# A change to a kernel

A Trainium2 kernel in raw Bass. Each change is traced through the code before it is run; then its result is given, and at the end why.

## The kernel

This version passes the check below. Parts that the changes do not touch are left out, as marked.

~~~python
from contextlib import ExitStack
import numpy as np
import concourse.bass as bass
from concourse import mybir
ALU = mybir.AluOpType
ACT = mybir.ActivationFunctionType
F32 = mybir.dt.float32
I32 = mybir.dt.int32
U32 = mybir.dt.uint32
F32R = mybir.dt.float32r
BF16 = mybir.dt.bfloat16
F16 = mybir.dt.float16
AX = mybir.AxisListType.X
P = 128
D = 512
KC = D // P
H = 16
LK = 12544
WIN = 9
TB = 8
NB = P // TB
WK = WIN * TB
FF = 1408
FM = FF // P
DI = 1024
DC = DI // P
# ... lines 27 to 41 stand in the diff
             kb=36736, s=42496, pT=32128, ocT=34176, ohT=38784)
L0A_W = dict(proj=21888, qkv=23936, ao=30080, inp=32128, xp=40320, dt=41600, out=42624, rows=46720)
L0A_T = dict(hT=16896, qkT=17408, v=18432, p=18944, pT=19968, cT=20992, ao=16896,
             u=17408, sz=18456, uc=19480, dl=20504, ud=21528, Bb=22552, Cb=24600, dA=26648,
# ... lines 46 to 54 stand in the diff
MOE_W = dict(ring=25344, router=41344, sg=41472, su=43520, sd=45568, eb=47616)
MOE_T = dict(msk=12288, big=13376, sm=15424, eg=16000, hh=16512, hT=17024, sgt=17536)
BIG = 48768
SLOT = 3072
SLOTS = 4
# ... lines 60 to 62 left out
        self.sem, self.names, self.n = sem, names, 0
        self.at = {name: i + 1 for i, name in enumerate(names)}
        assert len(self.at) == len(names)
    def done(self, name):
        assert self.names[self.n] == name, (self.names[self.n], name)
        self.n += 1
        return self.sem, 1
    def __getitem__(self, name):
        return self.sem, self.at[name]
PE_STEPS = [
# ... lines 73 to 79 stand in the diff
    "qn0 qa0 g1 g3 g5 g7 kb P0 PT0 oc oh0",
    "P1 wr0 z2 cs2 wr1 wr2 y_exp2 eA2 Bb2 Cb2 wt0 wt1 dA0 dA1 dA2 dA3 dA4 dA5 dA6 dA7 wt2",
    "e3",
    "wqT4",
    "qn5 kn5 v5 P5a P5b PT5 o5",
    "rt6 sg6"]
DVE_STEPS = [
    "idx xn0 xT0 qc0 qn0 qr0 qa0 g0 g2 g4 g6 g8 kc kr krT kb sub0 P0 PT0 oc oh0 x1",
# ... lines 88 to 94 stand in the diff
def build(nc, A, out):
    with ExitStack() as st:
        def sb(name, shape, dt=F32):
            return st.enter_context(nc.sbuf_tensor(name, shape, dt))
        def sem(name):
            return st.enter_context(nc.semaphore(name))
        big = sb("big", [P, BIG])
        base = nc.sbuf_base - 4 * BIG
# ... lines 103 to 116 stand in the diff
        cst = sb("cst", [P, 721])
        ones = sb("ones", [P, P])
        cols = sb("cols", [P, 204])
        sc = sb("sc", [P, 128])
# ... lines 121 to 126 left out
        pk = st.enter_context(nc.psum_tensor("pk", [P, 8, 512], F32))
        ident = cst[:, 0:128]
        ropeT = cst[:, 128:256]
        before = cst[:, 256:384]
# ... lines 131 to 134 left out
        def R(off, *shape, rows=P):
            n = 1
            for s in shape:
                n *= s
            v = big[0:rows, off:off + n]
            if len(shape) == 1:
                return v
            names = "abcd"[:len(shape)]
# ... lines 143 to 151 stand in the diff
        pool_s = Steps(sem("pool_steps"), POOL_STEPS)
# ... lines 153 to 157 left out
        gathered = sem("gathered")
        gathered2 = sem("gathered2")
        loads = {n: sem("ld_" + n) for n in (
# ... lines 161 to 186 stand in the diff
        hT_done = sem("expert_h_turned")
        hTc_done = sem("expert_hT_copied")
        dn_done = sem("expert_down_done")
        L = loads
        block = st.enter_context(nc.Block())
        @block.sync
        def _(sp):
            def load(dst, name, group):
                sp.dma_start(dst, A[name]).then_inc(L[group], 16)
            load(xres[:, :], "x", "x")
            load(cst[:, :], "cst", "cst")
            sp.dma_start(seg_i[:, 0:1], A["seg"].rearrange("a t -> t a")).then_inc(L["seg"], 16)
            sp.dma_start(seg_i[:, 1:1 + P], A["seg"].broadcast_to([P, P])).then_inc(L["seg"], 16)
# ... lines 200 to 213 left out
            sp.wait_ge(*dve_s["x1"])
            sp.dma_start(R(w["rows"], 4 * D), A["rows0"].broadcast_to([P, 4 * D])).then_inc(L["rows0"], 16)
# ... lines 216 to 222 left out
            sp.wait_ge(*dve_s["x2"])
            w = L1X_W
            load(R(w["wq"], 2048), "wq", "l1x_w")
# ... lines 226 to 248 stand in the diff
            load(R(w["kbv"], 2048), "kbv", "l1a_k")
            load(R(w["wo"], 8192), "wo5", "l1a_o")
            w = MOE_W
            load(R(w["router"], 128), "router", "shared")
# ... lines 253 to 255 left out
            sp.dma_start(R(w["eb"], NE), A["ebias"].broadcast_to([P, NE])).then_inc(L["shared"], 16)
            sp.wait_ge(*pe_s["qp5"])
            GU = 2 * 2 * P * KC
            moe = A["moe"]
            for s in range(SLOTS):
                sp.dma_start(R(MOE_W["ring"] + s * SLOT, GU), moe[s, :, 0:GU]).then_inc(L[f"gate_up{s}"], 16)
                sp.dma_start(R(MOE_W["ring"] + s * SLOT + GU, SLOT - GU), moe[s, :, GU:SLOT]).then_inc(L[f"down{s}"], 16)
            sp.wait_ge(*dve_s["x5"])
            sp.dma_start(R(MOE_T["msk"], 1088), A["moec"].broadcast_to([P, 1088])).then_inc(L["shared"], 16)
            with sp.Fori(1, NE // SLOTS) as i:
                for s in range(SLOTS):
                    weights = moe[bass.ds(i * SLOTS + s, 1)].rearrange("a p n -> (a p) n")
# ... lines 268 to 275 left out
        def _(pool):
# ... lines 277 to 297 left out
            for c in range(DC):
# ... lines 299 to 304 left out
                nc.gpsimd.tensor_tensor(R(t["dB"] + (c % 2) * 2048, NS, P),
                                        ud[:, c, :].unsqueeze(1).broadcast_to([P, NS, P]), Bb,
# ... lines 307 to 354 stand in the diff
        @block.tensor
        def _(pe):
            mm = nc.tensor.matmul
            def turn(dst, src, n=P):
                return nc.tensor.transpose(dst, src, ident[0:n, 0:n])
            def turn_x(k, bank, src=xn, name=None):
                pe.wait_ge(*dve_s[f"xn{k}"])
                for c in range(KC):
                    m = turn(pk[:, bank, c * P:(c + 1) * P], src[:, c * P:(c + 1) * P])
                m.then_inc(*pe_s.done(f"xT{k}"))
            def project_T(bank, w, x, cols_, kcs, m0=0):
                for m_ in range(cols_):
                    for c in range(kcs):
                        m = mm(pk[:, bank + m_ // 4, (m_ % 4) * P:(m_ % 4 + 1) * P],
                               w[:, c, (m0 + m_) * P:(m0 + m_ + 1) * P], x[:, c, :],
                               start=(c == 0), stop=(c == kcs - 1))
                return m
            def project(bank, w, x, n, kcs, n0=0, start=True, stop=True):
                for c in range(kcs):
                    m = mm(pk[:, bank, 0:n], x[:, c, :], w[:, c, n0:n0 + n],
                           start=(start and c == 0), stop=(stop and c == kcs - 1),
                           skip_group_check=not (start and stop))
                return m
# ... lines 378 to 502 left out
            pT = R(t["pT"], 8, P)
# ... lines 504 to 555 left out
            project_T(0, R(w["w1"], KC, FF), xT, FM, KC).then_inc(*pe_s.done("x13"))
            project_T(3, R(w["w2"], KC, FF), xT, FM, KC).then_inc(*pe_s.done("x23"))
            pe.wait_ge(*dve_s["h3"])
            pe.wait_ge(*act_s["wt2"])
            project(6, R(w["w3"], FM, D), R(t["h"], FM, P), D, FM).then_inc(*pe_s.done("y3"))
            w, t = L1X_W, L1X_T
            pe.wait_ge(*dve_s["wq4"])
            wq, wp = R(w["wq"], KC, D), R(w["wp"], KC, D)
            for c in range(KC):
                for m_ in range(KC):
                    m = turn(pk[:, c, m_ * P:(m_ + 1) * P], wq[:, m_, c * P:(c + 1) * P])
            m.then_inc(*pe_s.done("wqT4"))
            pe.wait_ge(*dve_s["x3"])
            for c in range(KC):
# ... lines 570 to 696 stand in the diff
            pe.wait_ge(L["l1a_q"], 64)
            project(1, R(w["qa"], KC, 384), xT, 384, KC).then_inc(*pe_s.done("ql5"))
            project(2, R(w["kva"], KC, 256), xT, 256, KC).then_inc(*pe_s.done("ckv5"))
            pe.wait_ge(*dve_s["ql5"])
            ql = R(t["ql"], 3, P)
# ... lines 702 to 706 left out
            turn(pk[:, 4, P:2 * P], R(t["kpe"], P)).then_inc(*pe_s.done("kT5"))
            pe.wait_ge(*dve_s["kT5"])
            qlT = R(t["qlT"], 3, P)
            project_T(0, R(w["qbn"], 3, 2048), qlT, H, 3).then_inc(*pe_s.done("qn5"))
# ... lines 711 to 728 left out
            pr = R(t["p"], H, P)
# ... lines 730 to 736 left out
            v, pT = R(t["v"], H, P), R(t["kn"], H, P)
# ... lines 738 to 757 left out
            def turn_h(e, s):
                hh = R(t["hh"] + (s % 2) * 256, 2, P)
# ... lines 760 to 799 left out
        def _(act):
            def copy(dst, src):
                return nc.scalar.activation(dst, src, ACT.Copy)
# ... lines 803 to 832 left out
            def ternary_round(k, n):
                wk = R(FFN_W[n], 5632)
                nc.scalar.activation(wk, wk, ACT.Identity, scale=sc[:, 112 + k:113 + k],
                                     bias=sc[:, 116:117]).then_inc(*act_s.done(f"wr{k}"))
# ... lines 837 to 862 left out
            for c in range(DC):
# ... lines 864 to 868 left out
                for s in range(NS):
                    m = nc.scalar.activation(dA[:, s, :], dl[:, c, :], ACT.Exp,
                                             scale=cols[:, 76 + c * NS + s:77 + c * NS + s])
# ... lines 872 to 875 left out
            nc.scalar.activation(e[:, 0:1024], pk[:, 0:2, :], ACT.Sigmoid)
# ... lines 877 to 958 stand in the diff
            two("v5", t["v"], 4).then_inc(*act_s.done("v5"))
            for k, half in enumerate("ab"):
                act.wait_ge(*dve_s["sub5" + half])
                p5 = R(t["p"] + 1024 * k, 1024)
                nc.scalar.activation(p5, p5, ACT.Exp, scale=float(192.0 ** -0.5)).then_inc(*act_s.done("P5" + half))
# ... lines 964 to 992 left out
        def _(dve):
            V = nc.vector
            n_chain = [0]
            def link(ins):
                n_chain[0] += 1
                ins.then_inc(dve_chain, 1)
                dve.wait_ge(dve_chain, n_chain[0])
            def step(ins, name):
                ins.then_inc(*dve_s.done(name))
                dve.wait_ge(*dve_s[name])
# ... lines 1003 to 1016 left out
            def bc(ap, *shape):
                return ap.broadcast_to(list(shape))
# ... lines 1019 to 1122 left out
            step(V.tensor_copy(R(t["pT"], 2, 512), pk[:, 0:2, :]), "PT1")
# ... lines 1124 to 1229 left out
            wq, wp = R(L1X_W["wq"], KC, D), R(L1X_W["wp"], KC, D)
# ... lines 1231 to 1238 left out
            dve.wait_ge(L["l1x_kv"], 32)
# ... lines 1240 to 1362 stand in the diff
            link(V.bn_aggr(sc[:, 8:10], bn[:, :]))
# ... lines 1364 to 1367 left out
            dve.wait_ge(L["l1a_k"], 48)
            ql, ckv = R(t["ql"], 384), R(t["ckv"], 256)
# ... lines 1370 to 1381 left out
            step(V.scalar_tensor_tensor(out=ql, in0=ql, scalar=rstd[:, 6:7], in1=R(t["rows"], 384), op0=ALU.mult, op1=ALU.mult), "ql5")
            link(V.scalar_tensor_tensor(out=ckv[:, 0:P], in0=ckv[:, 0:P], scalar=rstd[:, 7:8], in1=R(t["rows"] + 384, P), op0=ALU.mult, op1=ALU.mult))
# ... lines 1384 to 1493 left out
def kernel(**inputs):
    import concourse.bacc as bacc
    from concourse.bass_utils import run_bass_kernel_spmd as run
    I = {k: np.asarray(v) for k, v in inputs.items()}
# ... lines 1498 to 1546 left out
    kb = I[p + "wkv_b"].reshape(P, H, 2 * P)
# ... lines 1548 to 1564 left out
    A = {k: nc.dram_tensor("in_" + k, v.shape, mybir.dt.from_np(v.dtype), kind="ExternalInput").ap() for k, v in a.items()}
# ... lines 1566 to 1569 left out
~~~

## The check

Each version is built for the chip and then run in the instruction-level simulator with its race detector on. The run must end, and the outputs must be finite and agree with the reference within bounds. A version can fail by a data race, a semaphore race, a deadlock, NaN or inf, wrong values, a read of memory that it has not written, or a refusal by the build. The simulator fills memory that was never written with NaN and refuses most reads of bytes that still belong to an earlier tile. The race detector takes semaphore waits and drains, with what follows from them, as order. Queue order serves between TensorE's matmuls and transposes, except in the row-tile case below; on another engine it does not order a compute instruction's write after an earlier compute instruction's read, whatever the distance. It also counts as data races, when nothing orders them, two engines on one PSUM bank and 32-partition quadrant, reads included; two matmuls from different row tiles of one tiling mode into one bank and quadrant; and two Pool instructions in which different Q7 cores both read or both write the same 16 partitions, the cores being counted from each operand's start partition. A wait on an engine's compute instruction covers its earlier compute instructions. Most reads of SBUF or PSUM bytes last written under another tensor's name are refused, padding included.

## Change 1, to the kernel above

~~~diff
--- before.py
+++ after.py
@@ -27,15 +27,13 @@
 NS = 16
 NE = 32
 CAP = 5
-TA, TBB = 4, 3
-STEP = (TA + TBB) * P
-STEPS = LK // STEP
-VW = 97
-VL = 65
+KB = 512
+BLOCKS = (LK + KB - 1) // KB
+KEYS = [min(KB, LK - b * KB) for b in range(BLOCKS)]
+TILES = [n // P for n in KEYS]
+NT = LK // P
 MAGIC = 12582912.0
 NEG = 1.0e30
-SPLITS = [[], [0, 1], [2, 3], [], [0], [1, 2], [3], []]
-SHIFT = 15
 L0X_W = dict(dq=0, uq=768, qr=4864, uk=8960, kr=11008, kvc=11136, uv=11648, wo=13696)
 L0X_T = dict(g=32128, gT=36736, g2=41344, qn=42496, qr=44544, qa=46592,
              kcT=768, kcb=8320, kr=1920, krT=3072, krm=4864, vm=6016, vneg=7168,
@@ -46,9 +44,10 @@
              dB=32128, h=36224, hc=38272)
 FFN_W = dict(w1=0, w2=5632, w3=11264)
 FFN_T = dict(t=16896, e=16896, h=18304)
-L1X_W = dict(raw_kv=33536, wq=42752, wp=44800, rows=46848, ctx=40704)
-L1X_T = dict(v=11264, vf=16696, p=17720, pT=21816, o=22840, m=24392, qf=11264, ql=11776)
-L1X_R = dict(k=0, qs=7168, qh=12288, wh=25344, wl=29440, chA=33536, clA=35584, chB=37632, clB=39168)
+L1X_W = dict(raw_kv=33536, wq=42752, wp=44800, rows=46848, raw=(19712, 21760))
+L1X_T = dict(wqT=8192, k=(0, 2048), v=(4096, 6144), kb=(8192, 10240), vb=(12288, 14336), p=(16384, 18432),
+             oT=20480, rec=20992, qT=23808, mx=41728)
+L1X_R = dict(wh=25344, wl=29440, ch=(33536, 35584), cl=(37632, 39680), mrow=24320, ones=24832, mh=24960)
 L1A_W = dict(qa=25344, qbn=26880, qbp=33024, kva=39168, kbk=0, kbv=2048, wo=4096)
 L1A_T = dict(ql=12288, qlT=12672, ckv=13056, kT=13312, kpe=13568, p=13696, qn=15744, qp=17792,
              kn=19840, v=21888, rows=23936)
@@ -73,7 +72,7 @@
     "xT0 q_latent0 q_nope0 q_rope0 q_abs0 g0 g1 g2 g3 g4 g5 g6 g7 g8 kc kr krT kb S0 PT0 oc oh0 y0",
     "xT1 h1 qk1 v1 S1 PT1 c1 ao1 xT2 u2 gam2 z2 dt2 bc2 dl2 B2 C2 ys0 ys1 ys2 ys3 ys4 ys5 ys6 ys7 y2",
     "xT3 x13 x23 y3",
-    "wqT4 wpT4 xT4 q4 oT4 y4",
+    "wqT4 wpT4 xT4 q4 m4 oq4 oT4 y4",
     "xT5 ql5 ckv5 qlT5 kT5 qn5 qp5 kn5 S5 v5 PT5 o5 y5",
     "xT6 rt6 sg6 su6 sd6 pos6"]
 ACT_STEPS = [
@@ -88,7 +87,7 @@
     "xn1 xT1 h1 qk1 v1 sub1 P1 PT1 c1 ao1 xn2 xT2 wsum2 gam2 u2 conv2 wc0 dtbc2 wc1 dlin2 sp2 delta2 ud2 Bb2 Cb2 "
     "hc0 hc1 hc2 hc3 hc4 hc5 hc6 hc7 y2s y2 wc2 x2",
     "xn3 xT3 wq4 h3 kv4 x3",
-    "wqT4 wpT4 xn4 xT4 q4 o4 oT4 x4",
+    "wqT4 wpT4 xn4 xT4 q4 xm4 m4 on4 o4 oT4 x4",
     "xn5 xT5 ql5 kpe5 kT5 qn5 qp5 kn5 sub5a sub5b v5 P5a P5b PT5 o5 x5",
     "xn6 xT6 sel6 sg6 x6"]
 POOL_STEPS = ["dB0 dB1 dB2 dB3 dB4 dB5 dB6 dB7"]
@@ -103,14 +102,13 @@
         def half_tensor(name, off, *shape):
             return nc.alloc_sbuf_tensor_at(name, [P, *shape], F32R, offset=base + 4 * off)
         r = L1X_R
-        k_stack = [half_tensor("k_stack_a", r["k"], 4, 2, TA * P),
-                   half_tensor("k_stack_b", r["k"] + 8 * TA * P, 4, 2, TBB * P)]
-        q_stack = half_tensor("q_stack", r["qs"], H, 2, P)
-        q_h = half_tensor("q_h", r["qh"], 4, P)
         wkv_h = half_tensor("wkv_h", r["wh"], KC, 2 * D)
         wkv_l = half_tensor("wkv_l", r["wl"], KC, 2 * D)
-        ctx_h = [half_tensor("ctx_h_a", r["chA"], KC, TA * P), half_tensor("ctx_h_b", r["chB"], KC, TBB * P)]
-        ctx_l = [half_tensor("ctx_l_a", r["clA"], KC, TA * P), half_tensor("ctx_l_b", r["clB"], KC, TBB * P)]
+        ctx_h = [half_tensor("ctx_h_a", r["ch"][0], KC, KB), half_tensor("ctx_h_b", r["ch"][1], KC, KB)]
+        ctx_l = [half_tensor("ctx_l_a", r["cl"][0], KC, KB), half_tensor("ctx_l_b", r["cl"][1], KC, KB)]
+        neg_max_rows = half_tensor("neg_max_rows", r["mrow"], 512)
+        ones_r = half_tensor("ones_r", r["ones"], P)
+        neg_max_h = half_tensor("neg_max_h", r["mh"], H)
         xres = sb("xres", [P, D])
         xn = sb("xn", [P, D])
         xT = sb("xT", [P, KC, P])
@@ -143,9 +141,16 @@
             return v.rearrange(f"p ({' '.join(names)}) -> p {' '.join(names)}",
                                **dict(zip(names, shape)))
         rows0 = R(L0A_W["rows"], 4 * D)
-        vs_parts = [R(L1X_T["v"], TA * H * VW // 2).bitcast(BF16).rearrange("p (a b c) -> p a b c", a=TA, b=H),
-                    R(L1X_T["v"] + TA * H * VW // 2, TBB * H * VW // 2).bitcast(BF16).rearrange("p (a b c) -> p a b c", a=TBB, b=H)]
-        pT_parts = R(L1X_T["pT"], 1024).bitcast(F16).rearrange("p (a b c d) -> p a b c d", a=2, b=2, c=4)
+        ctx_raw = [R(o, KC, KB) for o in L1X_W["raw"]]
+        k_new = [R(o, 4, KB) for o in L1X_T["k"]]
+        v_new = [R(o, 4, D) for o in L1X_T["v"]]
+        k_old = [R(o, 4, KB) for o in L1X_T["kb"]]
+        v_old = [R(o, 4, D) for o in L1X_T["vb"]]
+        p_T = [R(o, 4, 512) for o in L1X_T["p"]]
+        qT = R(L1X_T["qT"], 4, P)
+        peak = R(L1X_T["mx"], BLOCKS, H)
+        k_spill = nc.dram_tensor("k_spill", (BLOCKS, P, 4, KB), F32).ap()
+        v_spill = nc.dram_tensor("v_spill", (BLOCKS, P, 4, D), F32).ap()
         pe_s = Steps(sem("pe_steps"), PE_STEPS)
         act_s = Steps(sem("act_steps"), ACT_STEPS)
         dve_s = Steps(sem("dve_steps"), DVE_STEPS)
@@ -161,26 +166,31 @@
             "x cst seg l0x_a l0x_b l0x_c l0x_d l0x_o cols rows0 l0a_a l0a_b l0a_c l0a_d w1 w2 w3 l1x_w l1x_kv "
             "ctx l1a_q l1a_k l1a_o shared gate_up0 gate_up1 gate_up2 gate_up3 down0 down1 down2 down3").split()}
         stored = sem("stored")
-        s_done = sem("scores_done")
-        k_done = sem("k_projected")
-        k_copied = sem("k_copied")
-        k_upper = sem("k_upper_written")
-        v_done = sem("v_projected")
-        v_copied = sem("values_copied")
-        v_split = sem("v_split")
         ctx_upper = sem("ctx_upper_written")
         ctx_split = sem("ctx_split")
-        pool_chain = sem("pool_chain")
+        proj_done = sem("keys_values_projected")
+        proj_copied = sem("keys_values_copied")
+        k_spilled = sem("keys_spilled")
+        v_spilled = sem("values_spilled")
+        s_done = sem("scores_done")
+        max_done = sem("block_max_done")
+        k_back = sem("keys_loaded")
+        v_back = sem("values_loaded")
+        st_done = sem("turned_scores_done")
         exp_done = sem("weights_done")
-        negm_done = sem("max_done")
-        corr_done = sem("correction_done")
-        t_done = sem("weights_turned")
-        t_upper = sem("turned_upper_written")
-        t_copied = sem("turned_split")
         pv_done = sem("values_summed")
-        o_scaled = sem("sum_scaled")
-        o_done = sem("sum_taken")
-        loop_chain = sem("loop_chain")
+        first_q = [8 * b for b in range(BLOCKS)]
+        PROJECTED = first_q[-1] + 4 + TILES[-1]
+        def quanta(b):
+            order = []
+            for g in range(4):
+                order.append(("k", g))
+                if g < TILES[b]:
+                    order.append(("v", g))
+            return order
+        def copied_after(b, what, g):
+            return first_q[b] + quanta(b).index((what, g)) + 1
+        first_t = [4 * b for b in range(BLOCKS)]
         gu_done = sem("gate_up_done")
         eg_done = sem("expert_exp_done")
         h_done = sem("expert_h_done")
@@ -226,23 +236,43 @@
             load(R(w["wp"], 2048), "wp", "l1x_w")
             load(R(w["raw_kv"], 4096), "wkv", "l1x_kv")
             sp.dma_start(R(w["rows"], 1024), A["rows4"].broadcast_to([P, 1024])).then_inc(L["l1x_kv"], 16)
-            raw = R(w["ctx"], KC, TA * P)
-            def ctx_tile(start, tiles):
-                sp.dma_start(raw[:, :, 0:tiles * P], A["ctxT"][:, :, bass.ds(start, tiles * P)]).then_inc(L["ctx"], 16)
-            ctx_tile(0, TA)
-            sp.wait_ge(ctx_split, 4)
-            ctx_tile(TA * P, TBB)
-            with sp.Fori(1, STEPS) as i:
-                sp.wait_ge(ctx_split, i * 8)
-                ctx_tile(i * STEP, TA)
-                sp.wait_ge(ctx_split, i * 8 + 4)
-                ctx_tile(i * STEP + TA * P, TBB)
-            sp.wait_ge(k_done, 8 * (STEPS - 1) + 8)
+            def ctx_block(b):
+                sp.dma_start(ctx_raw[b % 2][:, :, 0:KEYS[b]], A["ctxT"][:, :, b * KB:b * KB + KEYS[b]]).then_inc(L["ctx"], 16)
+            def spill(b):
+                n, nt = KEYS[b], TILES[b]
+                sp.wait_ge(proj_copied, copied_after(b, "k", 3))
+                sp.dma_start(k_spill[b, :, :, 0:n], k_new[b % 2][:, :, 0:n]).then_inc(k_spilled, 16)
+                sp.wait_ge(proj_copied, copied_after(b, "v", nt - 1))
+                sp.dma_start(v_spill[b, :, 0:nt, :], v_new[b % 2][:, 0:nt, :]).then_inc(v_spilled, 16)
+            def fetch(b):
+                n, nt = KEYS[b], TILES[b]
+                if b < 2:
+                    sp.wait_ge(*dve_s["q4"])
+                else:
+                    sp.wait_ge(st_done, first_t[b - 1])
+                sp.wait_ge(k_spilled, 16 * (b + 1))
+                sp.dma_start(k_old[b % 2][:, :, 0:n], k_spill[b, :, :, 0:n]).then_inc(k_back, 16)
+                if b >= 2:
+                    sp.wait_ge(pv_done, first_t[b - 1])
+                sp.wait_ge(v_spilled, 16 * (b + 1))
+                sp.dma_start(v_old[b % 2][:, 0:nt, :], v_spill[b, :, 0:nt, :]).then_inc(v_back, 16)
+            ctx_block(0)
+            ctx_block(1)
+            for b in range(BLOCKS):
+                if b + 2 < BLOCKS:
+                    sp.wait_ge(ctx_split, b + 1)
+                    ctx_block(b + 2)
+                spill(b)
+            fetch(0)
+            fetch(1)
+            sp.wait_ge(proj_done, PROJECTED)
             w = L1A_W
             load(R(w["qa"], 1536), "qa5", "l1a_q")
             load(R(w["kva"], 1024), "kva", "l1a_q")
             load(R(w["qbn"], 6144), "qbn", "l1a_q")
             load(R(w["qbp"], 6144), "qbp", "l1a_q")
+            for b in range(2, BLOCKS):
+                fetch(b)
             sp.wait_ge(*dve_s["x4"])
             sp.dma_start(R(L1A_T["rows"], D), A["rows5"].broadcast_to([P, D])).then_inc(L["l1a_k"], 16)
             load(R(w["kbk"], 2048), "kbk", "l1a_k")
@@ -307,48 +337,11 @@
                                         ALU.mult).then_inc(*pool_s.done(f"dB{c}"))
             inverse_root(3, 3)
             inverse_root(4, 4)
-            raw = R(L1X_W["ctx"], KC, TA * P)
-            tiles = (TA, TBB)
-            vf = R(L1X_T["vf"], 2, 512)
-            def ctx_lower(half, c, before_):
-                n = tiles[half] * P
-                pool.wait_ge(ctx_upper, before_ + 1)
-                nc.gpsimd.tensor_tensor(ctx_l[half][:, c, :], raw[:, c, 0:n], ctx_h[half][:, c, :].bitcast(F32),
-                                        ALU.subtract).then_inc(ctx_split, 1)
-            def v_parts(half, kt, buf, before_):
-                one = ones[:, 0:32].unsqueeze(1).broadcast_to([P, H, 32])
-                v3 = vs_parts[half][:, kt, :, :]
-                x = vf[:, buf, :].rearrange("p (h d) -> p h d", h=H)
-                pool.wait_ge(v_copied, before_ + 1)
-                nc.gpsimd.tensor_tensor(v3[:, :, 0:32], x, one, ALU.mult).then_inc(pool_chain, 1)
-                pool.wait_ge(pool_chain, before_ * 3 + 1)
-                nc.gpsimd.tensor_tensor(x, x, v3[:, :, 0:32], ALU.subtract).then_inc(pool_chain, 1)
-                pool.wait_ge(pool_chain, before_ * 3 + 2)
-                nc.gpsimd.tensor_tensor(v3[:, :, 33:65], x, one, ALU.mult).then_inc(pool_chain, 1)
-                pool.wait_ge(pool_chain, before_ * 3 + 3)
-                nc.gpsimd.tensor_tensor(v3[:, :, 65:97], x, v3[:, :, 33:65], ALU.subtract).then_inc(v_split, 1)
-            for c in range(KC):
-                ctx_lower(0, c, c)
-            for c in range(KC):
-                ctx_lower(1, c, 4 + c)
-            pool.wait_ge(*dve_s["q4"])
-            for g in range(4):
-                v_parts(0, g, g % 2, g)
-            def unit(u, i, last=False):
-                half, g = u // 4, u % 4
-                nxt = 1 - half
-                if not last:
-                    for c in SPLITS[u]:
-                        ctx_lower(half, c, i * 8 + (8 + 4 * half + c))
-                if not (last and half == 1) and g < tiles[nxt]:
-                    v_parts(nxt, g, u % 2, i * 7 + (4 + u if u < 4 else 3 + u))
-            unit(0, 0)
-            with pool.Fori(0, STEPS - 1) as i:
-                for u in range(1, 8):
-                    unit(u, i)
-                unit(0, i + 1)
-            for u in range(1, 8):
-                unit(u, STEPS - 1, last=True)
+            for b in range(BLOCKS):
+                n = KEYS[b]
+                pool.wait_ge(ctx_upper, b + 1)
+                nc.gpsimd.tensor_tensor(ctx_l[b % 2][:, :, 0:n], ctx_raw[b % 2][:, :, 0:n],
+                                        ctx_h[b % 2][:, :, 0:n].bitcast(F32), ALU.subtract).then_inc(ctx_split, 1)
             inverse_root(5, 5)
             inverse_root(6, 6, 2)
             inverse_root(7, 8)
@@ -570,127 +563,109 @@
                 for m_ in range(KC):
                     m = turn(pk[:, 4 + c, m_ * P:(m_ + 1) * P], wp[:, m_, c * P:(c + 1) * P])
             m.then_inc(*pe_s.done("wpT4"))
+            def project_keys(b, g):
+                n = KEYS[b]
+                i = copied_after(b, "k", g) - 1
+                if i >= 4:
+                    pe.wait_ge(proj_copied, i - 3)
+                gs = slice(g * P, (g + 1) * P)
+                for c in range(KC):
+                    for j, (a, x) in enumerate(((wkv_h, ctx_h), (wkv_l, ctx_h), (wkv_h, ctx_l))):
+                        m = mm(pk[:, 4 + i % 4, 0:n], a[:, c, gs], x[b % 2][:, c, 0:n],
+                               start=(c == 0 and j == 0), stop=(c == KC - 1 and j == 2))
+                m.then_inc(proj_done, 1)
+            def project_values(b, kt):
+                i = copied_after(b, "v", kt) - 1
+                if i >= 4:
+                    pe.wait_ge(proj_copied, i - 3)
+                ks = slice(kt * P, (kt + 1) * P)
+                for c in range(KC):
+                    for j, (x, a) in enumerate(((ctx_h, wkv_h), (ctx_h, wkv_l), (ctx_l, wkv_h))):
+                        m = mm(pk[:, 4 + i % 4, :], x[b % 2][:, c, ks], a[:, c, D:2 * D],
+                               start=(c == 0 and j == 0), stop=(c == KC - 1 and j == 2))
+                m.then_inc(proj_done, 1)
+            def scores(b, g):
+                n = KEYS[b]
+                pe.wait_ge(proj_copied, copied_after(b, "k", g))
+                if 4 * b + g:
+                    pe.wait_ge(max_done, 4 * b + g)
+                for j in range(4):
+                    r = slice(32 * j, 32 * j + 32)
+                    m = mm(pk[:, j, 0:n], qT[r, g, :], k_new[b % 2][r, g, 0:n], start=True, stop=True)
+                m.then_inc(s_done, 1)
+            def turned_scores(T):
+                b, kt = T // 4, T % 4
+                if kt == 0:
+                    pe.wait_ge(k_back, 16 * (b + 1))
+                if T >= 2:
+                    pe.wait_ge(exp_done, 2 * T - 1)
+                for j in range(4):
+                    r = slice(32 * j, 32 * j + 32)
+                    mm(pk[:, (4 * T + j) % 6, :], ones_r[r, :], neg_max_rows[r, :], start=True, stop=False,
+                       skip_group_check=True)
+                for g in range(4):
+                    for j in range(4):
+                        r = slice(32 * j, 32 * j + 32)
+                        m = mm(pk[:, (4 * T + j) % 6, g * P:(g + 1) * P], k_old[b % 2][r, g, kt * P:(kt + 1) * P],
+                               qT[r, g, :], start=False, stop=(g == 3), skip_group_check=True)
+                m.then_inc(st_done, 1)
+            def weigh(T):
+                b, kt = T // 4, T % 4
+                if kt == 0:
+                    pe.wait_ge(v_back, 16 * (b + 1))
+                pe.wait_ge(exp_done, 2 * T + 2)
+                for g in range(4):
+                    for j in range(4):
+                        h = 4 * g + j
+                        mm(pk[32 * j:32 * j + 32, 6, g * P:(g + 1) * P], v_old[b % 2][:, kt, 32 * h:32 * h + 32],
+                           p_T[T % 2][:, j, g * P:(g + 1) * P], start=(T == 0 and g == 0), stop=(T == NT - 1),
+                           skip_group_check=True)
+                for j in range(4):
+                    m = mm(pk[32 * j:32 * j + 32, 7, :], ones[:, 0:32], p_T[T % 2][:, j, :], start=(T == 0),
+                           stop=(T == NT - 1), skip_group_check=True)
+                m.then_inc(pv_done, 1)
+            def quantum(b, what, g):
+                (project_keys if what == "k" else project_values)(b, g)
             pe.wait_ge(*dve_s["wqT4"])
             pe.wait_ge(*act_s["wqT4"])
+            pe.wait_ge(*dve_s["wpT4"])
+            pe.wait_ge(*dve_s["kv4"])
+            pe.wait_ge(ctx_split, 1)
+            for what, g in quanta(0):
+                quantum(0, what, g)
             turn_x(4, 0)
             pe.wait_ge(*dve_s["xT4"])
-            pe.wait_ge(*dve_s["wpT4"])
-            project_T(1, R(t["p"], KC, D), xT, 4, KC).then_inc(*pe_s.done("q4"))
-            pr = (R(t["p"], 4, 512), R(t["p"] + 2048, 4, 512))
-            tiles = (TA, TBB)
-            def k_part(half, g, chunks=range(KC), bank=4):
-                n = tiles[half] * P
-                gs = slice(g * P, (g + 1) * P)
-                for c in chunks:
-                    for j, (a, b) in enumerate(((wkv_h, ctx_h), (wkv_l, ctx_h), (wkv_h, ctx_l))):
-                        m = mm(pk[:, bank, 0:n], a[:, c, gs], b[half][:, c, :],
-                               start=(c == 0 and j == 0), stop=(c == KC - 1 and j == 2))
-                if c == KC - 1:
-                    m.then_inc(k_done, 1)
-            def v_part(half, kt, bank=4):
-                ks = slice(kt * P, (kt + 1) * P)
-                for c in range(KC):
-                    for j, (a, b) in enumerate(((ctx_h, wkv_h), (ctx_h, wkv_l), (ctx_l, wkv_h))):
-                        m = mm(pk[:, bank, :], a[half][:, c, ks], b[:, c, D:2 * D],
-                               start=(c == 0 and j == 0), stop=(c == KC - 1 and j == 2))
-                m.then_inc(v_done, 1)
-            pe.wait_ge(ctx_split, 4)
+            project_T(1, R(t["wqT"], KC, D), xT, 4, KC).then_inc(*pe_s.done("q4"))
+            pe.wait_ge(*dve_s["q4"])
+            for b in range(1, BLOCKS):
+                pe.wait_ge(ctx_split, b + 1)
+                for what, g in quanta(b):
+                    quantum(b, what, g)
+                    if what == "k":
+                        scores(b - 1, g)
             for g in range(4):
-                k_part(0, g, bank=4 + g)
-            pe.wait_ge(*dve_s["q4"])
-            for kt in range(4):
-                v_part(0, kt, bank=kt)
-            def next_keys(u, i, chunks):
-                if u == 0:
-                    pe.wait_ge(ctx_split, i * 8 + 8)
-                if u == 4:
-                    pe.wait_ge(ctx_split, i * 8 + 12)
-                pe.wait_ge(v_copied, i * 7 + (4 + u if u < 4 else 3 + u))
-                pe.wait_ge(k_copied, i * 8 + (u + 4))
-                k_part(1 - u // 4, u % 4, chunks)
-            def unit(u, i, first=False, last=False, prev=None):
-                n_ = i * 8 + u
-                half, g = u // 4, u % 4
-                nt = tiles[half]
-                turn_w, weigh, pt = values(*(prev or (u, i)))
-                nxt = 1 - half
-                project_next = not (last and half == 1)
-                if project_next and u != 4:
-                    next_keys(u, i, (0, 1))
-                if not first:
-                    pe.wait_ge(exp_done, n_)
-                    turn_w(0)
-                    turn_w(1)
-                if project_next and u != 4:
-                    k_part(nxt, g, (2, 3))
-                if last and u == 4:
-                    pe.wait_ge(k_copied, n_ + 4)
-                for hh in range(4):
-                    for j in range(2):
-                        m = mm(pk[:, hh, 0:nt * P], q_stack[:, 4 * g + hh, j, :], k_stack[half][:, g, hh // 2, :],
-                               start=(j == 0), stop=(j == 1))
-                m.then_inc(s_done, 1)
-                if not first:
-                    if u == 1:
-                        pe.wait_ge(v_split, i * 7 + 4)
-                    if u == 5:
-                        pe.wait_ge(v_split, i * 7 + 7)
-                    weigh(0)
-                    turn_w(2)
-                    weigh(1)
-                    if pt == 4:
-                        turn_w(3)
-                if u == 3 and not last:
-                    next_keys(4, i, range(KC))
-                if project_next and g < tiles[nxt]:
-                    pe.wait_ge(k_copied, n_ + 5)
-                    v_part(nxt, g)
-                if not first:
-                    for kt in range(2, pt):
-                        weigh(kt)
-            def values(u, i):
-                pu = (u - 1) % 8
-                half, g = pu // 4, pu % 4
-                n_ = i * 8 + (u - 1)
-                tb = i * 28 + (4 * (u - 1) if u <= 4 else 16 + 3 * (u - 5))
-                def turn_w(kt):
-                    for hh in range(4):
-                        m = turn(pk[:, 6 + kt % 2, hh * P:(hh + 1) * P], pr[pu % 2][:, hh, kt * P:(kt + 1) * P])
-                    m.then_inc(t_done, 1)
-                def weigh(kt):
-                    pe.wait_ge(t_copied, tb + kt + 1)
-                    if kt == 0:
-                        pe.wait_ge(o_done, n_ + 1)
-                    for hh in range(4):
-                        for j, cols_ in enumerate((VW, VL)):
-                            m = mm(pk[:, 5, hh * VW:hh * VW + cols_], pT_parts[:, kt % 2, j, hh, :],
-                                   vs_parts[half][:, kt, 4 * g + hh, 0:cols_],
-                                   start=(kt == 0 and hh == 0 and j == 0), stop=(kt == tiles[half] - 1),
-                                   skip_group_check=True)
-                    if kt == tiles[half] - 1:
-                        m.then_inc(pv_done, 1)
-                return turn_w, weigh, tiles[half]
-            unit(0, 0, first=True)
-            with pe.Fori(0, STEPS - 1) as i:
-                for u in range(1, 8):
-                    unit(u, i)
-                unit(0, i + 1, prev=(8, i))
-            for u in range(1, 8):
-                unit(u, STEPS - 1, last=True)
-            turn_w, weigh, pt = values(8, STEPS - 1)
-            pe.wait_ge(exp_done, 8 * STEPS)
-            turn_w(0)
-            turn_w(1)
-            weigh(0)
-            turn_w(2)
-            weigh(1)
-            weigh(2)
+                scores(BLOCKS - 1, g)
+            pe.wait_ge(*dve_s["xm4"])
+            pe.wait_ge(proj_copied, PROJECTED)
+            for g in range(4):
+                m = turn(pk[:, 4, g * P:(g + 1) * P], xn[:, g * P:(g + 1) * P])
+            m.then_inc(*pe_s.done("m4"))
+            pe.wait_ge(*dve_s["m4"])
+            turned_scores(0)
+            for T in range(NT):
+                if T + 1 < NT:
+                    turned_scores(T + 1)
+                weigh(T)
+            pe.wait_ge(*dve_s["on4"])
+            for g in range(4):
+                m = turn(pk[:, 0, g * P:(g + 1) * P], R(t["oT"], 4, P)[:, g, :])
+            m.then_inc(*pe_s.done("oq4"))
             pe.wait_ge(*dve_s["o4"])
             for c in range(KC):
-                m = turn(pk[:, 0, c * P:(c + 1) * P], xn[:, c * P:(c + 1) * P])
+                m = turn(pk[:, 1, c * P:(c + 1) * P], xn[:, c * P:(c + 1) * P])
             m.then_inc(*pe_s.done("oT4"))
             pe.wait_ge(*dve_s["oT4"])
-            project(1, R(w["wq"], KC, D), xT, D, KC).then_inc(*pe_s.done("y4"))
+            project(2, R(w["wq"], KC, D), xT, D, KC).then_inc(*pe_s.done("y4"))
             w, t = L1A_W, L1A_T
             turn_x(5, 0)
             pe.wait_ge(*dve_s["xT5"])
@@ -877,82 +852,48 @@
             nc.scalar.activation(e[:, 1024:FF], pk[:, 2, 0:384], ACT.Sigmoid).then_inc(*act_s.done("e3"))
             t = L1X_T
             act.wait_ge(*pe_s["wqT4"])
-            copy(R(t["p"], 4, 512)[:, 2:4], pk[:, 2:4, :]).then_inc(*act_s.done("wqT4"))
+            copy(R(t["wqT"], 4, 512)[:, 2:4], pk[:, 2:4, :]).then_inc(*act_s.done("wqT4"))
             scale = float(32.0 ** -0.5)
-            pr = (R(t["p"], 4, 512), R(t["p"] + 2048, 4, 512))
-            tiles = (TA, TBB)
-            M = R(t["m"], 5, 16)
-            raw = R(L1X_W["ctx"], KC, TA * P)
-            vf = R(t["vf"], 2, 512)
-            def ctx_high(half, c):
-                nc.scalar.activation(ctx_h[half][:, c, :], raw[:, c, 0:tiles[half] * P], ACT.Copy).then_inc(ctx_upper, 1)
-            def k_high(half, g, before_, bank=4):
-                n = tiles[half] * P
-                act.wait_ge(k_done, before_ + 1)
-                for tile, r in ((0, slice(0, 64)), (1, slice(64, 128))):
-                    m = nc.scalar.activation(k_stack[half][r, g, tile, :], pk[r, bank, 0:n], ACT.Identity,
-                                             bias=cols[r, 72 + g:73 + g])
-                    m.then_inc(k_upper, 1)
-            def v_copy(buf, before_, same_buffer=False, bank=4):
-                act.wait_ge(v_done, before_ + 1)
-                if not isinstance(before_, int) or before_ >= 2:
-                    act.wait_ge(v_split, before_ if same_buffer else before_ - 1)
-                copy(vf[:, buf, :], pk[:, bank, :]).then_inc(v_copied, 1)
-            def turned(u, i, kt):
-                pu = (u - 1) % 8
-                tb = i * 28 + (4 * (u - 1) if u <= 4 else 16 + 3 * (u - 5))
-                if kt < tiles[pu // 4]:
-                    act.wait_ge(t_done, tb + kt + 1)
-                    copy(pT_parts[:, kt % 2, 0, :, :].rearrange("p a b -> p (a b)"), pk[:, 6 + kt % 2, :]).then_inc(t_upper, 1)
-            def unit(u, i, first=False, last=False, prev=None):
-                n_ = i * 8 + u
-                half, g = u // 4, u % 4
-                n = tiles[half] * P
-                if not first:
-                    turned(*(prev or (u, i)), 0)
-                    turned(*(prev or (u, i)), 1)
-                if not (last and half == 1):
-                    k_high(1 - half, g, n_ + 4)
-                if not first:
-                    turned(*(prev or (u, i)), 2)
-                    turned(*(prev or (u, i)), 3)
-                act.wait_ge(negm_done, n_ + 1)
-                nc.scalar.activation(M[:, 3, 4 * g:4 * g + 4], M[:, 2, 4 * g:4 * g + 4], ACT.Exp,
-                                     scale=scale).then_inc(corr_done, 1)
-                for hh in range(4):
-                    if hh == 2 and not (last and half == 1) and g < tiles[1 - half]:
-                        v_copy(u % 2, i * 7 + (4 + u if u < 4 else 3 + u), same_buffer=(u == 4))
-                    m = nc.scalar.activation(pr[u % 2][:, hh, 0:n], pk[:, hh, 0:n], ACT.Exp,
-                                             bias=M[:, 1, 4 * g + hh:4 * g + hh + 1], scale=scale)
-                m.then_inc(exp_done, 1)
-                if not last:
-                    for c in SPLITS[u]:
-                        if c == 0:
-                            act.wait_ge(L["ctx"], i * 32 + (48 + 16 * half))
-                            act.wait_ge(v_done, i * 7 + (4 if half == 0 else 7))
-                            act.wait_ge(k_done, i * 8 + (4 if half == 0 else 8))
-                        ctx_high(half, c)
-            act.wait_ge(L["ctx"], 16)
+            def ctx_high(b):
+                n = KEYS[b]
+                act.wait_ge(L["ctx"], 16 * (b + 1))
+                if b >= 2:
+                    act.wait_ge(proj_done, first_q[b - 1])
+                nc.scalar.activation(ctx_h[b % 2][:, :, 0:n], ctx_raw[b % 2][:, :, 0:n], ACT.Copy).then_inc(ctx_upper, 1)
+            def take(b, what, g):
+                i = copied_after(b, what, g) - 1
+                act.wait_ge(proj_done, i + 1)
+                if what == "k":
+                    if b >= 2 and g == 0:
+                        act.wait_ge(k_spilled, 16 * (b - 1))
+                        act.wait_ge(s_done, 4 * (b - 1))
+                    n = KEYS[b]
+                    m = nc.scalar.activation(k_new[b % 2][:, g, 0:n], pk[:, 4 + i % 4, 0:n], ACT.Identity,
+                                             bias=cols[:, 72 + g:73 + g])
+                else:
+                    if b >= 2 and g == 0:
+                        act.wait_ge(v_spilled, 16 * (b - 1))
+                    m = copy(v_new[b % 2][:, g, :], pk[:, 4 + i % 4, :])
+                m.then_inc(proj_copied, 1)
+            def weights(T):
+                act.wait_ge(st_done, T + 1)
+                if T >= 2:
+                    act.wait_ge(pv_done, T - 1)
+                for half in range(2):
+                    b0 = (4 * T + 2 * half) % 6
+                    nc.scalar.activation(p_T[T % 2][:, 2 * half:2 * half + 2, :], pk[:, b0:b0 + 2, :], ACT.Exp,
+                                         scale=scale).then_inc(exp_done, 1)
             act.wait_ge(*dve_s["kv4"])
-            for c in range(KC):
-                ctx_high(0, c)
-            act.wait_ge(L["ctx"], 32)
-            for c in range(KC):
-                ctx_high(1, c)
             act.wait_ge(L["cols"], 16)
-            for g in range(4):
-                k_high(0, g, g, bank=4 + g)
-            for kt in range(4):
-                v_copy(kt % 2, kt, bank=kt)
-            unit(0, 0, first=True)
-            with act.Fori(0, STEPS - 1) as i:
-                for u in range(1, 8):
-                    unit(u, i)
-                unit(0, i + 1, prev=(8, i))
-            for u in range(1, 8):
-                unit(u, STEPS - 1, last=True)
-            for kt in range(4):
-                turned(8, STEPS - 1, kt)
+            ctx_high(0)
+            ctx_high(1)
+            for b in range(BLOCKS):
+                for i, (what, g) in enumerate(quanta(b)):
+                    take(b, what, g)
+                    if i == 1 and b >= 1 and b + 1 < BLOCKS:
+                        ctx_high(b + 1)
+            for T in range(NT):
+                weights(T)
             t = L1A_T
             two("qn5", t["qn"], 0).then_inc(*act_s.done("qn5"))
             two("kn5", t["kn"], 0).then_inc(*act_s.done("kn5"))
@@ -1240,123 +1181,47 @@
             raw_kv = R(L1X_W["raw_kv"], KC, 2 * D)
             link(V.tensor_copy(wkv_h[:, :, :], raw_kv))
             step(V.tensor_tensor(wkv_l[:, :, :], raw_kv, wkv_h[:, :, :].bitcast(F32), ALU.subtract), "kv4")
-            V.memset(q_stack[:, :, :, :].rearrange("p a b c -> p (a b c)").bitcast(F32), 0.0)
-            V.memset(R(L1X_T["o"], H * VW), 0.0)
             dve.wait_ge(*pe_s["y3"])
             step(V.tensor_tensor(xres[:, :], pk[:, 6, :], xres[:, :], ALU.add), "x3")
             w, t = L1X_W, L1X_T
             wq, wp = R(w["wq"], KC, D), R(w["wp"], KC, D)
             dve.wait_ge(*pe_s["wqT4"])
-            step(V.tensor_copy(R(t["p"], 2, 512), pk[:, 0:2, :]), "wqT4")
+            step(V.tensor_copy(R(t["wqT"], 2, 512), pk[:, 0:2, :]), "wqT4")
             dve.wait_ge(*pe_s["wpT4"])
             step(V.tensor_copy(R(w["wq"], 4, 512), pk[:, 4:8, :]), "wpT4")
             layernorm(4, xres[:, :], xn[:, :], None)
             fake_quant([xn[:, :]], 16, "xn4")
             copy_xT(4, 0)
             dve.wait_ge(*pe_s["q4"])
-            qf, ql = R(t["qf"], 4, P), R(t["ql"], 4, P)
-            link(V.tensor_tensor(qf, pk[:, 1, :].rearrange("p (m t) -> p m t", m=4),
-                                 bc(cols[:, 68:72].unsqueeze(2), P, 4, P), ALU.add))
-            link(V.tensor_copy(q_h[:, :, :], qf))
-            link(V.tensor_tensor(ql, qf, q_h[:, :, :].bitcast(F32), ALU.subtract))
-            for hh in range(4):
-                src = slice(32 * hh, 32 * hh + 32)
-                for r0 in (32 * (hh % 2), 64 + 32 * (hh % 2)):
-                    for j, x in enumerate((q_h[src, :, :].bitcast(F32), ql[src, :, :])):
-                        m = V.tensor_copy(q_stack[r0:r0 + 32, hh:H:4, j, :], x)
-            link(m)
-            for vp in vs_parts:
-                for kt in range(vp.shape[1]):
-                    m = V.memset(vp[:, kt, :, 32:33].rearrange("p a b -> p (a b)"), 1.0)
-            link(m)
-            M = R(t["m"], 5, 16)
-            V.memset(M[:, 4, :], 0.0).then_inc(o_done, 1)
-            step(V.memset(M[:, 0, :], -3.0e38), "q4")
-            O = R(t["o"], H, VW)
-            scale = float(32.0 ** -0.5)
-            tiles = (TA, TBB)
-            def k_low(half, g, before_, bank=4):
-                n = tiles[half] * P
-                for tile, src, dst in ((0, slice(0, 64), slice(64, 128)), (1, slice(64, 128), slice(0, 64))):
-                    dve.wait_ge(k_upper, before_ * 2 + (1 + tile))
-                    m = V.scalar_tensor_tensor(out=k_stack[half][dst, g, tile, :], in0=pk[src, bank, 0:n],
-                                               scalar=cols[src, 72 + g:73 + g],
-                                               in1=k_stack[half][src, g, tile, :].bitcast(F32),
-                                               op0=ALU.add, op1=ALU.subtract)
-                m.then_inc(k_copied, 1)
-            for g in range(4):
-                k_low(0, g, g, bank=4 + g)
-            def unit(u, i, last=False, first=False, prev=None):
-                n_ = i * 8 + u
-                half, g = u // 4, u % 4
-                n = tiles[half] * P
-                h4 = slice(4 * g, 4 * g + 4)
-                nxt = 1 - half
-                project_next = not (last and half == 1)
-                if not first:
-                    turned_low(*(prev or (u, i)), 0)
-                    turned_low(*(prev or (u, i)), 1)
-                if project_next:
-                    k_low(nxt, g, n_ + 4)
-                dve.wait_ge(s_done, n_ + 1)
-                V.tensor_reduce(M[:, 4, h4], pk[:, 0:4, 0:n], AX, ALU.max).then_inc(loop_chain, 1)
-                dve.wait_ge(loop_chain, n_ * 4 + 1)
-                V.tensor_tensor(M[:, 4, h4], M[:, 4, h4], M[:, 0, h4], ALU.max).then_inc(loop_chain, 1)
-                dve.wait_ge(loop_chain, n_ * 4 + 2)
-                V.tensor_tensor(M[:, 2, h4], M[:, 0, h4], M[:, 4, h4], ALU.subtract).then_inc(loop_chain, 1)
-                V.tensor_scalar(M[:, 1, h4], M[:, 4, h4], -scale, SHIFT * float(np.log(2.0)), ALU.mult,
-                                ALU.add).then_inc(negm_done, 1)
-                dve.wait_ge(loop_chain, n_ * 4 + 3)
-                V.tensor_copy(M[:, 0, h4], M[:, 4, h4]).then_inc(loop_chain, 1)
-                dve.wait_ge(loop_chain, n_ * 4 + 4)
-                if not first:
-                    turned_low(*(prev or (u, i)), 2)
-                    turned_low(*(prev or (u, i)), 3)
-                if not first:
-                    scale_sum(*(prev or (u, i)))
-                    take_sum(*(prev or (u, i)))
-            def turned_low(u, i, kt):
-                pu = (u - 1) % 8
-                tb = i * 28 + (4 * (u - 1) if u <= 4 else 16 + 3 * (u - 5))
-                if kt < tiles[pu // 4]:
-                    dve.wait_ge(t_upper, tb + kt + 1)
-                    V.tensor_tensor(pT_parts[:, kt % 2, 1, :, :].rearrange("p a b -> p (a b)"), pk[:, 6 + kt % 2, :],
-                                    pT_parts[:, kt % 2, 0, :, :].rearrange("p a b -> p (a b)"),
-                                    ALU.subtract).then_inc(t_copied, 1)
-            def scale_sum(u, i):
-                g = (u - 1) % 4
-                h4 = slice(4 * g, 4 * g + 4)
-                dve.wait_ge(corr_done, i * 8 + u)
-                V.tensor_tensor(O[:, h4, :], O[:, h4, :], bc(M[:, 3, h4].unsqueeze(2), P, 4, VW), ALU.mult).then_inc(o_scaled, 1)
-            def take_sum(u, i):
-                g = (u - 1) % 4
-                h4 = slice(4 * g, 4 * g + 4)
-                dve.wait_ge(pv_done, i * 8 + u)
-                dve.wait_ge(o_scaled, i * 8 + u)
-                V.tensor_tensor(O[:, h4, :], pk[:, 5, 0:4 * VW].rearrange("p (h d) -> p h d", h=4), O[:, h4, :], ALU.add).then_inc(o_done, 1)
-            unit(0, 0, first=True)
-            with dve.Fori(0, STEPS - 1) as i:
-                for u in range(1, 8):
-                    unit(u, i)
-                unit(0, i + 1, prev=(8, i))
-            for u in range(1, 8):
-                unit(u, STEPS - 1, last=True)
-            for kt in range(4):
-                turned_low(8, STEPS - 1, kt)
-            scale_sum(8, STEPS - 1)
-            take_sum(8, STEPS - 1)
-            dve.wait_ge(o_done, 8 * STEPS + 1)
-            link(V.reciprocal(sc[:, 16:32], O[:, :, 32]))
-            link(V.tensor_tensor(O[:, :, 33:65], O[:, :, 33:65], O[:, :, 65:97], ALU.add))
-            link(V.tensor_tensor(O[:, :, 0:32], O[:, :, 0:32], O[:, :, 33:65], ALU.add))
-            link(V.tensor_tensor(xn[:, :].rearrange("p (h d) -> p h d", h=H), O[:, :, 0:32],
-                                 bc(sc[:, 16:32].unsqueeze(2), P, H, 32), ALU.mult))
-            link(V.tensor_tensor(xn[:, :], xn[:, :], R(w["rows"], D), ALU.add))
+            step(V.tensor_tensor(qT, pk[:, 1, :].rearrange("p (m t) -> p m t", m=4),
+                                 bc(cols[:, 68:72].unsqueeze(2), P, 4, P), ALU.add), "q4")
+            link(V.memset(xn[:, :], 0.0))
+            link(V.memset(ones_r[:, :].bitcast(F32), 1.0))
+            for b in range(BLOCKS):
+                for g in range(4):
+                    dve.wait_ge(s_done, 4 * b + g + 1)
+                    V.tensor_reduce(peak[:, b, 4 * g:4 * g + 4], pk[:, 0:4, 0:KEYS[b]], AX, ALU.max).then_inc(max_done, 1)
+            dve.wait_ge(max_done, 4 * BLOCKS)
+            link(V.tensor_reduce(sc[:, 16:32], peak.rearrange("p b h -> p h b"), AX, ALU.max))
+            link(V.tensor_scalar(sc[:, 32:48], sc[:, 16:32], -1.0, None, ALU.mult))
+            link(V.tensor_copy(neg_max_h[:, :], sc[:, 32:48]))
+            link(V.tensor_tensor(sc[:, 48:64], sc[:, 32:48], neg_max_h[:, :].bitcast(F32), ALU.subtract))
+            parts = xn[:, :].rearrange("p (g j r) -> p g j r", g=4, j=4)
+            link(V.tensor_copy(parts[:, :, :, 0], sc[:, 32:48].rearrange("p (g j) -> p g j", g=4)))
+            link(V.tensor_tensor(parts[:, :, :, 0], parts[:, :, :, 0], sc[:, 48:64].rearrange("p (g j) -> p g j", g=4), ALU.subtract))
+            step(V.tensor_copy(parts[:, :, :, 1], sc[:, 48:64].rearrange("p (g j) -> p g j", g=4)), "xm4")
+            dve.wait_ge(*pe_s["m4"])
+            step(V.tensor_copy(neg_max_rows[:, :], pk[:, 4, :]), "m4")
+            dve.wait_ge(pv_done, NT)
+            link(V.reciprocal(R(t["rec"], 512), pk[:, 7, :]))
+            step(V.tensor_tensor(R(t["oT"], 512), pk[:, 6, :], R(t["rec"], 512), ALU.mult), "on4")
+            dve.wait_ge(*pe_s["oq4"])
+            link(V.tensor_tensor(xn[:, :], pk[:, 0, :], R(w["rows"], D), ALU.add))
             fake_quant([xn[:, :]], 32, "o4")
             dve.wait_ge(*pe_s["oT4"])
-            step(V.tensor_copy(xT[:, :, :].rearrange("p a b -> p (a b)"), pk[:, 0, :]), "oT4")
+            step(V.tensor_copy(xT[:, :, :].rearrange("p a b -> p (a b)"), pk[:, 1, :]), "oT4")
             dve.wait_ge(*pe_s["y4"])
-            link(V.tensor_tensor(xres[:, :], pk[:, 1, :], xres[:, :], ALU.add))
+            link(V.tensor_tensor(xres[:, :], pk[:, 2, :], xres[:, :], ALU.add))
             step(V.tensor_tensor(xres[:, :], xres[:, :], R(w["rows"] + D, D), ALU.add), "x4")
             w, t = L1A_W, L1A_T
             link(V.bn_stats(bn[:, :], xres[:, :]))
~~~

### Trace

1. Hunks in order.
   - Constants: KB=512, BLOCKS=25, KEYS (24 of 512, then 256), TILES (24 of 4, then 2), NT=98. The layouts L1X_W, L1X_T and L1X_R are replaced.
   - PE steps gain m4 and oq4. DVE steps gain xm4, m4 and on4.
   - The F32R tensors become wkv_h/l, ctx_h/l, neg_max_rows, ones_r and neg_max_h.
   - New views ctx_raw, k_new, v_new, k_old, v_old, p_T, qT and peak appear, with DRAM spills and new semaphores.
   - SP loads context blocks, spills K and V, and fetches them back.
   - Pool forms ctx_l per block.
   - PE projects into banks 4-7, scores into 0-3, turned scores into 0-5, sums into 6 and 7.
   - ACT splits, copies projections and exponentiates.
   - DVE takes block maxima, builds the negated maximum rows and normalises.

2. Do the layout ranges collide? k_new is 0-4096, v_new 4096-8192, k_old 8192-12288, v_old 12288-16384, p_T 16384-20480. oT is 20480-20992 and rec 20992-21504. ctx_raw is 19712-23808, qT 23808-24320, neg_max_rows 24320-24832, ones_r to 24960, neg_max_h to 24976. wkv_h starts at 25344, wkv_l ends at 33536, ctx_h runs to 37632, ctx_l to 41728, and peak (400) to 42128, below wq at 42752. Overlaps in time: p_T/oT/rec with ctx_raw, wqT with k_old[0], ctx_h with raw_kv. The first is separated because PE waits for every ctx_split before the st_done that ACT needs. The second is separated by `sp.wait_ge(*dve_s["q4"])`, behind PE's q4. The third is separated by `act.wait_ge(*dve_s["kv4"])`.

3. Projection counts. A full block has eight quanta k0 v0 k1 v1 k2 v2 k3 v3. Block 24 has k0 v0 k1 v1 k2 k3. first_q[24]=192, so PROJECTED=192+4+2=198, which is the number issued. Quantum i writes bank 4+i%4. For i=4 PE waits proj_copied>=1 and for i=197 it waits >=194, in each case the earlier user of that bank. The first four need wpT4's banks emptied, and `pe.wait_ge(*dve_s["wpT4"])` closes that.

4. Context buffers. SP reloads raw[b%2] for b+2 after ctx_split b+1, which follows ACT's ctx_upper and Pool's read. ACT rewrites ctx_h for b>=2 after proj_done first_q[b-1], the end of block b-2. At b=2 that is 8, exactly block 0. Pool's ctx_l write is behind ctx_upper, which is behind the same wait. Pool's older ctx_h read is known done through PE's ctx_split wait before those projections. No gap here.

5. Spills and reloads. take(2,"k",0) waits k_spilled 16 and s_done 4, so block 0 has been stored and scored. take(2,"v",0) waits v_spilled 16. SP stores k after copied_after(b,"k",3), 7 for block 0, and v after 8. For block 24 these are 198 and 196, both reachable. fetch(2) waits st_done 4 and pv_done 4, which is all of block 0. PE's k_back and v_back waits are cumulative, yet could a later DMA fill an earlier count? fetch(0) and fetch(1) share k_back with both in flight, so a total of 16 could be met by a mixture of two DMAs. The Trainium skill's DMA page warns of this. However, SP waits `proj_done, PROJECTED` only after issuing both, so neither completion is awaited by SP. PE waits 16 for block 0 while block 1's load may also be counting. That is a possible ambiguity; whether the detector objects depends on how it models DMA increments, and both loads normally end much earlier. The ctx loads, issued two deep on L["ctx"], and shared groups such as "l1x_w" have similar form, but the latter are awaited at their totals. This stays a secondary suspicion.

6. Scores. Row group j writes only bank j, so no two row tiles share a bank within this phase. Before item 4b+g PE waits max_done 4b+g, meaning DVE has read the prior contents. At b=0,g=0, xT4 and q4 have emptied banks 0 and 1, while wqT4 from both DVE and ACT emptied 0-3. Item 99 waits 99 and DVE finishes at 100. Sound.

7. Maximum rows. xn is zeroed after q4, following PE's read of it. The two parts go to rows 32j and 32j+1. Bank 4 is taken for the transpose after proj_copied 198, and DVE's copy raises m4 before turned_scores(0). ones_r and neg_max_rows are written under their own names. The matmul row ranges start at 0, 32, 64 and 96, which is legal.

8. Turned scores: which banks, and who frees them? The bank is `(4 * T + j) % 6`.
   - T=0: banks 0,1,2,3 for j=0..3.
   - T=1: banks 4,5,0,1.
   - T=2: banks 2,3,4,5.
   - T=3: banks 0,1,2,3.
   
   The last two banks of T are the first two of T-1, read by ACT's half 0 of T-1, whose increment brings exp_done to 2(T-1)+1=2T-1. The code waits `if T >= 2: pe.wait_ge(exp_done, 2 * T - 1)`. At T=2 that is 3, at T=50 it is 99, at T=97 it is 193, all correct. At T=1 the needed count is 1, but the condition skips the wait.

9. Does another wait cover T=1? PE issues `turned_scores(0)`, then in the loop with T=0 `turned_scores(1)`, and only afterwards weigh(0) with `exp_done, 2`. In turned_scores(1), kt=1, so the k_back wait is skipped too. Thus PE runs straight from T=0 into T=1. ACT's weights(0) waits only st_done 1, then reads banks 0:2 with Exp. PE writes all partitions of bank 0 (j=2) and bank 1 (j=3) with nothing after that read. PE write and ACT read touch the same bank and quadrants unordered: a data race on every schedule. In addition, bank 0 receives row tile 0 at T=0 and row tile 2 at T=1 with no semaphore between them. The tensor queue order does not serve across row tiles of one tiling mode in one bank and quadrant, so that is a second unordered pair.

10. Remaining places. p_T[T%2] is rewritten after pv_done T-1, the end of weigh(T-2). weigh uses column tiles j on quadrants of banks 6 and 7; start at T=0,g=0 clears bits for each quadrant once, and later g find clear bits and overwrite, so sums are right. Banks 6 and 7 were emptied by proj_copied 198. DVE reads 6 and 7 after pv_done 98. oq4, oT4 and y4 use banks 0, 1 and 2 after all exps. Loads of the next layer at 25344-40192 follow proj_done 198, and those at 0-12288 follow x4.

11. Weighing. The certain fault is the missing exp_done wait at T=1, where banks 0 and 1 are rewritten while the first exponentials read them. The shared k_back count is a lesser possibility. No build refusal or deadlock shows in the printed lines. The forecast is a data race in PSUM.

Verdict before the run: it fails with a data race (chance of passing: 4 in 100).

### Result

The version failed with a semaphore race.

~~~text
SemaphoreRace: Activation (I-9457) waits for semaphore $130 ld_ctx >= 16, which can be met by SP (I-91) (incremented it to 16) and also by SP (I-92) (incremented it to 32): on hardware the wait may pass after either.
~~~

## Trying a fix

Step 5 names it: `ctx_block(0)` and `ctx_block(1)` share `ld_ctx`, so either meets the wait for 16. Each parity needs its own count, likewise for `k_spilled`, `v_spilled`, `k_back` and `v_back`. Steps 8 and 9's missing `exp_done` wait at T=1 is mended too.

~~~diff
--- before.py
+++ after.py
@@ -165,5 +165,5 @@
         loads = {n: sem("ld_" + n) for n in (
             "x cst seg l0x_a l0x_b l0x_c l0x_d l0x_o cols rows0 l0a_a l0a_b l0a_c l0a_d w1 w2 w3 l1x_w l1x_kv "
-            "ctx l1a_q l1a_k l1a_o shared gate_up0 gate_up1 gate_up2 gate_up3 down0 down1 down2 down3").split()}
+            "ctx0 ctx1 l1a_q l1a_k l1a_o shared gate_up0 gate_up1 gate_up2 gate_up3 down0 down1 down2 down3").split()}
         stored = sem("stored")
         ctx_upper = sem("ctx_upper_written")
@@ -171,10 +171,10 @@
         proj_done = sem("keys_values_projected")
         proj_copied = sem("keys_values_copied")
-        k_spilled = sem("keys_spilled")
-        v_spilled = sem("values_spilled")
+        k_spilled = [sem("keys_spilled_a"), sem("keys_spilled_b")]
+        v_spilled = [sem("values_spilled_a"), sem("values_spilled_b")]
         s_done = sem("scores_done")
         max_done = sem("block_max_done")
-        k_back = sem("keys_loaded")
-        v_back = sem("values_loaded")
+        k_back = [sem("keys_loaded_a"), sem("keys_loaded_b")]
+        v_back = [sem("values_loaded_a"), sem("values_loaded_b")]
         st_done = sem("turned_scores_done")
         exp_done = sem("weights_done")
@@ -238,11 +238,11 @@
             sp.dma_start(R(w["rows"], 1024), A["rows4"].broadcast_to([P, 1024])).then_inc(L["l1x_kv"], 16)
             def ctx_block(b):
-                sp.dma_start(ctx_raw[b % 2][:, :, 0:KEYS[b]], A["ctxT"][:, :, b * KB:b * KB + KEYS[b]]).then_inc(L["ctx"], 16)
+                sp.dma_start(ctx_raw[b % 2][:, :, 0:KEYS[b]], A["ctxT"][:, :, b * KB:b * KB + KEYS[b]]).then_inc(L[f"ctx{b % 2}"], 16)
             def spill(b):
                 n, nt = KEYS[b], TILES[b]
                 sp.wait_ge(proj_copied, copied_after(b, "k", 3))
-                sp.dma_start(k_spill[b, :, :, 0:n], k_new[b % 2][:, :, 0:n]).then_inc(k_spilled, 16)
+                sp.dma_start(k_spill[b, :, :, 0:n], k_new[b % 2][:, :, 0:n]).then_inc(k_spilled[b % 2], 16)
                 sp.wait_ge(proj_copied, copied_after(b, "v", nt - 1))
-                sp.dma_start(v_spill[b, :, 0:nt, :], v_new[b % 2][:, 0:nt, :]).then_inc(v_spilled, 16)
+                sp.dma_start(v_spill[b, :, 0:nt, :], v_new[b % 2][:, 0:nt, :]).then_inc(v_spilled[b % 2], 16)
             def fetch(b):
                 n, nt = KEYS[b], TILES[b]
@@ -251,10 +251,10 @@
                 else:
                     sp.wait_ge(st_done, first_t[b - 1])
-                sp.wait_ge(k_spilled, 16 * (b + 1))
-                sp.dma_start(k_old[b % 2][:, :, 0:n], k_spill[b, :, :, 0:n]).then_inc(k_back, 16)
+                sp.wait_ge(k_spilled[b % 2], 16 * (b // 2 + 1))
+                sp.dma_start(k_old[b % 2][:, :, 0:n], k_spill[b, :, :, 0:n]).then_inc(k_back[b % 2], 16)
                 if b >= 2:
                     sp.wait_ge(pv_done, first_t[b - 1])
-                sp.wait_ge(v_spilled, 16 * (b + 1))
-                sp.dma_start(v_old[b % 2][:, 0:nt, :], v_spill[b, :, 0:nt, :]).then_inc(v_back, 16)
+                sp.wait_ge(v_spilled[b % 2], 16 * (b // 2 + 1))
+                sp.dma_start(v_old[b % 2][:, 0:nt, :], v_spill[b, :, 0:nt, :]).then_inc(v_back[b % 2], 16)
             ctx_block(0)
             ctx_block(1)
@@ -597,6 +597,6 @@
                 b, kt = T // 4, T % 4
                 if kt == 0:
-                    pe.wait_ge(k_back, 16 * (b + 1))
-                if T >= 2:
+                    pe.wait_ge(k_back[b % 2], 16 * (b // 2 + 1))
+                if T >= 1:
                     pe.wait_ge(exp_done, 2 * T - 1)
                 for j in range(4):
@@ -613,5 +613,5 @@
                 b, kt = T // 4, T % 4
                 if kt == 0:
-                    pe.wait_ge(v_back, 16 * (b + 1))
+                    pe.wait_ge(v_back[b % 2], 16 * (b // 2 + 1))
                 pe.wait_ge(exp_done, 2 * T + 2)
                 for g in range(4):
@@ -857,5 +857,5 @@
             def ctx_high(b):
                 n = KEYS[b]
-                act.wait_ge(L["ctx"], 16 * (b + 1))
+                act.wait_ge(L[f"ctx{b % 2}"], 16 * (b // 2 + 1))
                 if b >= 2:
                     act.wait_ge(proj_done, first_q[b - 1])
@@ -866,5 +866,5 @@
                 if what == "k":
                     if b >= 2 and g == 0:
-                        act.wait_ge(k_spilled, 16 * (b - 1))
+                        act.wait_ge(k_spilled[b % 2], 16 * (b // 2))
                         act.wait_ge(s_done, 4 * (b - 1))
                     n = KEYS[b]
@@ -873,5 +873,5 @@
                 else:
                     if b >= 2 and g == 0:
-                        act.wait_ge(v_spilled, 16 * (b - 1))
+                        act.wait_ge(v_spilled[b % 2], 16 * (b // 2))
                     m = copy(v_new[b % 2][:, g, :], pk[:, 4 + i % 4, :])
                 m.then_inc(proj_copied, 1)
~~~

With one semaphore per buffer parity, each next increment is issued only after the wait on the previous one has passed. The largest even count is 208 and the largest odd count 192, both reachable. The wait for `exp_done` 1 at T=1 orders banks 0 and 1. Five more semaphores are needed. The main risk is a clash in parts not printed, such as `sc[:, 32:64]`, or a numerical bound. Chance of passing: 72 in 100.

The patched version passed the check.

The pass confirms that the parity counters leave the check nothing to report, and the patch cures the fault: the loads stay two deep and nothing of the change is given up. The wait at T=1 gives up the overlap of `turned_scores(1)` with the first exponentials. The counters of the spills and fetches and the `exp_done` hunk were not tested alone, so each is argued, not proven; the patched version was not run on a chip.

## Why change 1 failed

The Trainium skill's DMA page ("Why a DMA increments its semaphore by 16 and not by 1") decides it: the engines of a DMA finish independently, so with two DMAs in flight on one semaphore a wait below their total can pass on a mixture of both. The page reports stale reads from this on trn2, so a chip could make `ctx_h[0]` from bytes of `ctx_raw[0]` not yet loaded. Before the change, `sp.wait_ge(ctx_split, 4)` stood between the first two context loads, behind ACT's wait for the first.

The trace in hindsight. Step 5 saw that the ctx loads are "issued two deep on L["ctx"]", yet left the matter "a secondary suspicion", having said of the `k_back` loads that they "normally end much earlier". Usual timing gives no order, and the DMA page that it cites describes the hazard. Step 4 closed the context buffers without testing `act.wait_ge(L["ctx"], 16 * (b + 1))` at b=0 against the two unseparated loads.

Step 5 also took `k_spilled` 16 to mean that block 0 was stored. SP can issue block 1's key store, after `proj_copied` 15, before block 0's completes, so a mixture could fill that count. The same holds for the value stores and the wait for `v_spilled` 16.

Steps 8 and 9 found a second fault, which stands by the code and the PSUM collision rule. The failing run stopped before reaching it, and the patched version mends it with `if T >= 1`, so no run showed it. Step 11 ranked it above a semaphore fault that lies earlier in the kernel.

To carry over. When a change issues two DMAs on one semaphore, and the second is ordered neither after the first's completion nor after the wait for it, test each intermediate wait: a count below the total in flight names neither transfer. Some other wait between them, such as the one for `proj_copied` 15, does not help. Usual timing closes nothing.
